# A change to a kernel

A Trainium2 kernel in raw Bass. Each change is traced through the code before it is run; then its result is given, and at the end why.

## The inputs

From the reference program:

~~~python
kernel_name = 'mk_gnn_ffn_d2_gnn_r8_e9f0b8'
~~~

The reference program's inputs, by name, type and shape:

~~~text
x: float32 [6250, 256]
src: int32 [100000]
dst: int32 [100000]
edge_weight: float32 [100000]
L0_gnn_W1: float32 [256, 256]
L0_gnn_al1: float32 [2, 128]
L0_gnn_ar1: float32 [2, 128]
L0_gnn_b1: float32 [2, 128]
L0_gnn_W2: float32 [256, 256]
L0_gnn_al2: float32 [1, 256]
L0_gnn_ar2: float32 [1, 256]
L0_gnn_b2: float32 [1, 256]
L0_ffn_Wg: float32 [256, 8]
L0_ffn_bg: float32 [8]
L0_ffn_W1: float32 [8, 256, 512]
L0_ffn_b1: float32 [8, 512]
L0_ffn_W2: float32 [8, 512, 256]
L0_ffn_b2: float32 [8, 256]
L1_gnn_W1: float32 [256, 256]
L1_gnn_b1: float32 [256]
L1_gnn_W2: float32 [256, 256]
L1_gnn_b2: float32 [256]
L1_gnn_gamma: float32 [256]
L1_gnn_beta: float32 [256]
L1_ffn_Wr: float32 [256, 8]
L1_ffn_br: float32 [8]
L1_ffn_W1: float32 [8, 256, 512]
L1_ffn_b1: float32 [8, 512]
L1_ffn_W2: float32 [8, 512, 256]
L1_ffn_b2: float32 [8, 256]
L1_ffn_gamma: float32 [256]
L1_ffn_beta: float32 [256]
~~~

## The kernel

This version passes the check below. Parts that the changes do not touch are left out, as marked.

~~~python
import concourse.bass as bass
from concourse import mybir
from contextlib import ExitStack
F32 = mybir.dt.float32
BF16 = mybir.dt.bfloat16
I32 = mybir.dt.int32
I16 = mybir.dt.int16
ALU = mybir.AluOpType
ACT = mybir.ActivationFunctionType
AX = mybir.AxisListType
N, D, E = 6250, 256, 100000
HALVES = D // 128
TILE, GROUP_TILES, WIN = 128, 8, 80
GE = TILE * GROUP_TILES
GROUPS = -(-E // GE)
EP = GROUPS * GE
TILES = EP // TILE
NT, CT = 112, 4
CH = NT * CT
CHUNKS = -(-N // CH)
NP = CHUNKS * CH
NA = NP + WIN
PAD_DST = N
UNROLL = 8
PAIR_TILES = 2 * GROUP_TILES
MAX_STEPS = GROUPS + -(-NP // WIN)
LOOPS = (GROUPS - 2) // UNROLL
LONG_LOOPS = -(-(MAX_STEPS - 2) // UNROLL)
# ... lines 29 to 41 left out
BIG = 1.0e30
EXPERTS, HID = 8, 512
HC = HID // 128
# ... lines 45 to 55 stand in the diff
        self.nc, self.name, self.ctx, self.sems = nc, name, ExitStack(), []
    def __enter__(self):
        return self
# ... lines 59 to 64 left out
    def sb(self, name, shape, dt=F32):
        return self.ctx.enter_context(self.nc.sbuf_tensor(f"{self.name}_{name}", shape, dt))
    def ps(self, name, shape, dt=F32):
        return self.ctx.enter_context(self.nc.psum_tensor(f"{self.name}_ps_{name}", shape, dt))
    def sem(self, name):
        self.sems.append(self.nc.alloc_semaphore(f"{self.name}_s_{name}"))
        return self.sems[-1]
    def block(self):
        return self.ctx.enter_context(self.nc.Block())
def make_identity(nc, pool, ident, sem):
    pool.memset(ident[:, :], 0.0).then_inc(sem, 1)
    pool.wait_ge(sem, 1)
    pool.affine_select(out=ident[:, :], in_=ident[:, :], compare_op=ALU.not_equal, fill=1.0, base=0,
                       pattern=[[-1, 128]], channel_multiplier=1).then_inc(sem, 1)
def plan_steps(nc, io, keep, dram):
    with Phase(nc, "plan") as ph:
# ... lines 81 to 87 left out
        last = ph.sb("last", [128, GROUPS], I32)
# ... lines 89 to 120 left out
        loaded, cols_in, iotas, made, stored, tabs, nils, agg_clear = (
            ph.sem(n) for n in ("loaded", "cols_in", "iotas", "made", "stored", "tabs", "nils", "agg_clear"))
        idsem = ph.sem("idsem")
        block = ph.block()
# ... lines 125 to 151 left out
        def _(act):
            act.wait_ge(nils, 1)
            pieces = [(r, min(r + 1280, NODE_ROWS)) for r in range(0, NODE_ROWS, 1280)]
            for lo, hi in pieces:
                act.dma_start(dram["agg"][lo:hi, :].rearrange("(p r) w -> p (r w)", p=128),
                              nil[:, 0:(hi - lo) // 128 * AGG_W]).then_inc(agg_clear, 16)
            for t, w in ((dram["h2"], D + 1), (dram["x2"], D)):
                act.dma_start(t[NP:NODE_ROWS, :].rearrange("(p r) w -> p (r w)", p=128), nil[:, 0:LEAD * w]).then_inc(agg_clear, 16)
            act.wait_ge(agg_clear, 16 * (len(pieces) + 2))
# ... lines 161 to 287 left out
class SecondRows:
# ... lines 289 to 353 left out
    def turn(self, pe, v, k):
# ... lines 355 to 380 left out
    def scale(self, dve, v, k, turn):
        dve.wait_ge(self.agg_in[k], turn * 16 + 16)
        heads_of = self.a[k][:, :].rearrange("p (h w) -> p h w", w=HEAD_W)
        dve.tensor_scalar(self.inv[:, :], heads_of[:, :, HEAD_W - 1], 1e-30, None, ALU.max)
        dve.drain()
        dve.reciprocal(self.inv[:, :], self.inv[:, :])
        dve.drain()
        dve.wait_ge(self.turned2, v + 1)
        for hf in range(HALVES):
            dve.tensor_scalar(self.h[k][:, hf * 128:(hf + 1) * 128], heads_of[:, hf, 0:128], self.inv[:, hf:hf + 1], None, ALU.mult)
        dve.drain().then_inc(self.h_ready2, 1)
    def split(self, dve, v, k):
# ... lines 393 to 405 left out
def edge_walk(nc, keep, dram, name, table, heads, nodes=None):
    H, gat = max(heads, 1), heads > 0
    HW = D // H + 1
    HS = HW + 2 if gat else HW
# ... lines 410 to 414 left out
    with Phase(nc, name) as ph:
        Z = [ph.sb(f"rows{k}", [128, PT, RW]) for k in range(UNROLL // 2)]
        idx = [ph.sb(f"idx{k}", [128, GROUP_TILES], I32) for k in range(UNROLL)]
# ... lines 418 to 428 left out
        if gat:
# ... lines 430 to 456 left out
            X, L = ph.sb("x", [128, 2, H, CT1]), ph.sb("l", [128, 2, H, CT1])
            LOADS = 16 * (2 + 2 + 2 + 2)
            inputs = [ph.sem(f"inputs{k}") for k in range(INS)]
            (cols4, el_turned, ends_ready, ends_turned, ins_ready, ins_turned, max_ready, x_ready, w_ready,
             sp_tick, row_tick) = (ph.sem(n) for n in (
                 "cols4", "el_turned", "ends_ready", "ends_turned", "ins_ready", "ins_turned", "max_ready",
                 "x_ready", "w_ready", "sp_tick", "row_tick"))
        gathered = [ph.sem(f"gathered{k}") for k in range(UNROLL)]
# ... lines 465 to 472 stand in the diff
        AHEAD = 2
        def row_of(eng, v):
            return eng.value_load(keep["seqtab"][0:1, bass.ds(v, 1)], min_val=0, max_val=NODE_ROWS - TILE)
        def pairs_left(eng):
            return eng.value_load(keep["tail"][0:1, 1:2], min_val=LEAST_TAIL // 2, max_val=NODE_TILES // 2)
        def turns(eng):
            return eng.value_load(keep["n0tab"][0:1, STEP_TAB:STEP_TAB + 1], min_val=LOOPS, max_val=LONG_LOOPS)
# ... lines 480 to 483 left out
        if gat:
            @block.sync
            def _(sp):
                def load(p, q):
                    sp.wait_ge(cols4, p + 1)
                    sp.sem_inc(sp_tick, 1)
                    for j in range(2):
# ... lines 491 to 494 left out
                        sp.dma_start(erw[q][:, j, :], er_rows[bass.ds(n0, WIN), :]).then_inc(inputs[q], 16)
                        sp.dma_start(R[q][j * GROUP_TILES * H:(j + 1) * GROUP_TILES * H, :],
                                     dram[f"reset{H}"][bass.ds(g * (GROUP_TILES * H), GROUP_TILES * H), :]) \
                          .then_inc(inputs[q], 16)
# ... lines 499 to 512 stand in the diff
                if node:
                    node.start_sp(sp)
# ... lines 515 to 523 left out
                if node:
# ... lines 525 to 528 left out
                    with sp.Fori(0, left) as i:
# ... lines 530 to 532 left out
                        node.store(sp, i * 2 + (u + 1), 0, row_of(sp, i * 2 + (u + 1)))
                    node.store(sp, left * 2 + u, 1, row_of(sp, left * 2 + u))
                    node.finish_sp(sp, [left + (n * (PAIRS // 2) + 1)] * 2)
# ... lines 536 to 548 stand in the diff
                pool.sem_inc(pool_tick, 1)
                for t in range(GROUP_TILES):
                    pool.indirect_dma_start(
                        out=Z[k // 2][:, k % 2 * GROUP_TILES + t, :], out_offset=None, in_=table,
                        in_offset=bass.IndirectOffsetOnAxis(ap=idx[k][:, t:t + 1], axis=0)).then_inc(gathered[k], 16)
# ... lines 554 to 560 left out
        def _(act):
            def copy_idx(s, k):
                g = group(act, s)
                act.activation(idx[k][:, :], keep["src"][:, bass.ds(g * GROUP_TILES, GROUP_TILES)],
                               ACT.Copy).then_inc(idx_ready, 1)
# ... lines 566 to 573 left out
            def exps(p, q):
# ... lines 575 to 577 left out
                act.activation(W[q][:, :, :], Dd[:, :, :], ACT.Exp, scale=-1.0).then_inc(w_ready, 1)
                act.wait_ge(w_ready, p + 1)
                act.sem_inc(act_tick, 1)
            def scale(s, k, w):
                act.wait_ge(hot0_ready, s + 1)
                act.wait_ge(done8, s + (UNROLL + 1 - HOTS))
                for t in range(GROUP_TILES):
                    col = k % 2 * GROUP_TILES + t
                    last = act.activation(S[k % HOTS][:, H - 1, t, :], S0[k % HOTS][:, t, :], ACT.Copy,
                                          scale=w[:, H - 1, col:col + 1] if gat else weight[k][:, t:t + 1])
                last.then_inc(scaled_ready, 1)
            def window(s, k, started):
# ... lines 590 to 593 left out
                act.activation(wsb[k % 2][:, :], P[k % 2][0:WIN, 0:AW], ACT.Copy).then_inc(win_ready2, 1)
                act.wait_ge(win_ready2, s + 3)
                act.dma_start(agg[bass.ds(n0, WIN), 0:AW], wsb[k % 2][:, :]).then_inc(stored, 16)
# ... lines 597 to 599 left out
            act.wait_ge(consts, 1)
# ... lines 601 to 883 left out
def layer_norm_stats(dve, x, stats, mv):
    for t in range(CT):
        dve.bn_stats(stats[:, t, :], x[:, t, :])
    dve.drain()
    for t in range(CT):
        dve.bn_aggr(mv[:, t, :], stats[:, t, :])
    dve.drain()
    dve.tensor_scalar(mv[:, :, 1:2], mv[:, :, 1:2], LN_EPS, None, ALU.add)
def normalise(dve, out, x, mv, rstd):
    dve.reciprocal(rstd[:, :], mv[:, :, 1])
    dve.drain()
    for t in range(CT):
        dve.tensor_scalar(out[:, t, :], x[:, t, :], mv[:, t, 0:1], rstd[:, t:t + 1], ALU.subtract, ALU.mult)
# ... lines 897 to 908 left out
def chunk_rows(ap, c):
    return ap[bass.ds(c * CH, CH), :].rearrange("(t p) w -> p t w", p=NT)
def attention_rows(nc, io, keep, dram):
    H = 2
    HW = D // H + 1
    HS, AW = HW + 2, D + 2 * H
# ... lines 915 to 929 left out
        stats = ph.sb("stats", [NT, CT, 6])
        mv = ph.sb("mv", [NT, CT, 2])
        rstd = ph.sb("rstd", [NT, CT])
# ... lines 933 to 937 left out
        w_in, augmented, var_ready, std_ready, h_used2, tr_ready = (sems[n] for n in (
            "w_in", "augmented", "var_ready", "std_ready", "h_used2", "tr_ready"))
        tr_used1, hT_ready, z_tiles8, z_copied4, er_done = (sems[n] for n in (
            "tr_used1", "hT_ready", "z_tiles8", "z_copied4", "er_done"))
        h_ready, ones_set, stored2, zeros, tick, ptick = (sems[n] for n in (
            "h_ready", "ones_set", "stored2", "zeros", "tick", "ptick"))
        x_in, store = (sems["x_in0"], sems["x_in1"]), (sems["store0"], sems["store1"])
        block = ph.block()
        TURNS = CHUNKS // 2
# ... lines 947 to 1058 left out
def after_attention(nc, io, keep, dram):
    ident = keep["ident"]
    with Phase(nc, "post") as ph:
# ... lines 1062 to 1065 left out
        before = ph.sb("before", [NT, EXPERTS, EXPERTS])
# ... lines 1067 to 1069 left out
        x1 = [ph.sb(f"x1{k}", [NT, CT, D]) for k in range(2)]
        h = [ph.sb(f"h{k}", [NT, CT, D]) for k in range(2)]
        stats, mv, rstd = ph.sb("stats", [NT, CT, 6]), ph.sb("mv", [NT, CT, 2]), ph.sb("rstd", [NT, CT])
# ... lines 1073 to 1083 left out
        x_in, agg_in, store = (x_in0, x_in1), (agg_in0, agg_in1), (store0, store1)
        block = ph.block()
        TURNS = CHUNKS // 2
# ... lines 1087 to 1115 left out
        def _(act):
            act.wait_ge(w_in, 64)
            def std(c, k, used):
                act.wait_ge(var_ready, c + 1)
                act.activation(mv[:, :, 1:2], mv[:, :, 1:2], ACT.Sqrt).then_inc(std_ready, 1)
                act.wait_ge(tr_ready, c + 1)
                for hf in range(HALVES):
                    last = act.activation(hT[:, hf, :], psT[hf][:, 0:CH], ACT.Copy)
                last.then_inc(hT_ready, 1)
            pipeline(act, (std, 1))
        @block.tensor
        def _(pe):
            pe.wait_ge(w_in, 64)
            def gate(c, k, used):
                pe.wait_ge(hT_ready, c + 1)
# ... lines 1131 to 1140 left out
        def _(dve):
            dve.wait_ge(w_in, 64)
            def residual(c, k, used):
                dve.wait_ge(agg_in[k], used * 16 + 16)
# ... lines 1145 to 1149 left out
                dve.wait_ge(stored2, c + 1)
# ... lines 1151 to 1156 left out
                dve.drain().then_inc(var_ready, 1)
                dve.wait_ge(std_ready, c + 1)
# ... lines 1159 to 1181 left out
def dispatch(nc, io, keep, dram):
    TT = CHUNKS * CT
    with Phase(nc, "disp") as ph:
# ... lines 1185 to 1187 left out
        within = ph.sb("within", [NT, TT, EXPERTS])
        tot = ph.sb("tot", [NT, EXPERTS, TT])
        run = ph.sb("run", [NT, EXPERTS, TT])
        flat1 = ph.sb("flat1", [NT, EXPERTS * TT])
        cnt, cnti = ph.sb("cnt", [NT, EXPERTS]), ph.sb("cnti", [NT, EXPERTS], I32)
        blk, blki = ph.sb("blk", [NT, EXPERTS]), ph.sb("blki", [NT, EXPERTS], I32)
# ... lines 1194 to 1220 stand in the diff
            sp.dma_start(keep["blktab"][:, 0:MAX_BLOCKS], dram["blk"]).then_inc(tab, 16)
            sp.wait_ge(tab, 32)
# ... lines 1223 to 1250 stand in the diff
            pe.wait_ge(iot, 2)
# ... lines 1252 to 1257 stand in the diff
            dve.memset(flat1[:, :], 1.0)
# ... lines 1259 to 1264 stand in the diff
            dve.drain()
            dve.tensor_tensor_scan(run[:, :, :].rearrange("p e t -> p (e t)"), flat1[:, :],
                                   tot[:, :, :].rearrange("p e t -> p (e t)"), 0.0, ALU.mult, ALU.add)
# ... lines 1268 to 1292 left out
            dve.tensor_copy(keep["blktab"][:, MAX_BLOCKS:MAX_BLOCKS + 1], nbh[:, :])
            dve.tensor_scalar(keep["blktab"][:, MAX_BLOCKS + 1:MAX_BLOCKS + 2], nbh[:, :], 1.0, None, ALU.subtract)
# ... lines 1295 to 1297 left out
            dve.tensor_scalar(hi[:, :, :], pos[:, :, :], -float(SLOTS), None, ALU.add)
            dve.drain()
# ... lines 1300 to 1317 stand in the diff
    with Phase(nc, "exp") as ph:
        W1 = [ph.sb(f"w1{k}", [128, HALVES, HID]) for k in range(2)]
# ... lines 1320 to 1324 left out
        g = [ph.sb(f"g{k}", [128, HC, BLOCK]) for k in range(2)]
        y = [ph.sb(f"y{k}", [128, BT, D]) for k in range(2)]
# ... lines 1327 to 1335 stand in the diff
        pair = ph.sem("pair")
        block = ph.block()
        LOADS = 4 * 16
        def turns(eng):
            return eng.value_load(keep["blktab"][0:1, MAX_BLOCKS:MAX_BLOCKS + 1], min_val=1, max_val=MAX_BLOCKS // 2)
        def all_but_one(eng):
            return eng.value_load(keep["blktab"][0:1, MAX_BLOCKS + 1:MAX_BLOCKS + 2], min_val=1,
                                  max_val=MAX_BLOCKS // 2 - 1)
        def ahead(eng, front, back):
            m = all_but_one(eng)
            front(0, 0, 0)
            with eng.Fori(0, m) as i:
                back(i * 2, 0, i, lambda: front(i * 2 + 1, 1, i))
                back(i * 2 + 1, 1, i, lambda: front(i * 2 + 2, 0, i + 1))
            back(m * 2, 0, m, lambda: front(m * 2 + 1, 1, m))
# ... lines 1351 to 1362 stand in the diff
                sp.sem_inc(tick, 1)
                for to, ap in ((W1, io["ffn_W1"][one, :, :].rearrange("o (k p) n -> p (o k) n", p=128)),
                               (W2, io["ffn_W2"][one, :, :].rearrange("o (k p) n -> p (o k) n", p=128)),
                               (b1, io["ffn_b1"][one, :, :].rearrange("o p k -> (o p) k")),
# ... lines 1367 to 1386 stand in the diff
                for k in range(2):
                    b = i * 2 + k
                    for hc in range(HC):
                        act.wait_ge(hid_done, b * HC + (hc + 1))
                        act.activation(g[k][:, hc, :], psH[hc % 2][:, 0:BLOCK], ACT.Gelu, bias=b1[k][:, hc:hc + 1]) \
                           .then_inc(g_ready, 1)
        @block.tensor
# ... lines 1394 to 1400 stand in the diff
                                            h[k][:, t, hf * 128:(hf + 1) * 128], ident[:, :])
                last.then_inc(tr_done, 1)
            def products(b, k, turn, next_transposes):
                def down(hc):
                    pe.wait_ge(g_ready, b * HC + (hc + 1))
# ... lines 1406 to 1409 left out
                pe.wait_ge(ins[k], turn * LOADS + LOADS)
                pe.wait_ge(hT_ready, b + 1)
                for hc in range(HC):
# ... lines 1413 to 1415 left out
                    last.then_inc(hid_done, 1)
# ... lines 1417 to 1421 left out
                down(HC - 1).then_inc(y_done, 1)
            ahead(pe, transposes, products)
# ... lines 1424 to 1439 stand in the diff
                dve.wait_ge(y_ready, b + 1)
                dve.sem_inc(psy_used2, 1)
                dve.sem_inc(block_used2, 1)
            ahead(dve, copy, rows)
def combine(nc, io, keep, dram):
    with Phase(nc, "comb") as ph:
        x1 = [ph.sb(f"x1{k}", [NT, CT, D]) for k in range(2)]
        ya = [ph.sb(f"ya{k}", [NT, 2, CT, D]) for k in range(2)]
# ... lines 1448 to 1519 stand in the diff
    ident, acc, agg, table = keep["ident"], keep["acc"], dram["agg"], dram["h2"]
    with Phase(nc, "walk3") as ph:
        Z = [ph.sb(f"rows{k}", [128, PT, HW]) for k in range(PAIRS)]
        idx = [ph.sb(f"idx{k}", [128, GROUP_TILES], I32) for k in range(UNROLL)]
# ... lines 1524 to 1532 left out
        gathered = [ph.sem(f"gathered{k}") for k in range(UNROLL)]
        (idx_ready, local_ready, hot0_ready, hot_ready, scaled_ready, done8, win_ready2, stored, consts, pool_tick,
         act_tick, pe_tick, dve_tick, sp_tick) = (ph.sem(n) for n in (
# ... lines 1536 to 1544 left out
        h2, x2, x3, h3 = ([ph.sb(f"n_{n}{k}", [TILE, D]) for k in range(2)] for n in ("h2_", "x2_", "x3_", "h3_"))
# ... lines 1546 to 1550 left out
        y_ready1, beta_rows = ph.sem("n_y_ready1"), ph.sem("n_beta_rows")
        stats = ph.sb("n_stats", [TILE, 6])
        mv1, mv2 = ph.sb("n_mv1", [TILE, 2]), [ph.sb(f"n_mv2{k}", [TILE, 2]) for k in range(2)]
        rstd, rstd3, shift = (ph.sb("n_" + n, [TILE, 1]) for n in ("rstd", "rstd3", "shift"))
        psA, psH, psRX, psT = (ph.ps("n_" + n, [128, 512]) for n in ("mean", "hid", "rows", "t"))
        psR, psX = psRX[:, 0:D], psRX[:, D:2 * D]
        agg_in, rows_in, x_landed, h_landed = ([ph.sem(f"n_{n}{k}") for k in range(2)]
                                               for n in ("agg_in", "rows_in", "x_landed", "h_landed"))
        (w_in, mean_ready2, mean_turned1, meanT_ready1, hid_done1, g_ready1, msg_done2, var1, std1, x3_ready2, var2,
         std2, norm_ready, h3_ready2, turned2, acc_done1) = (ph.sem("n_" + n) for n in (
             "w_in", "mean_ready2", "mean_turned1", "meanT_ready1", "hid_done1", "g_ready1", "msg_done2", "var1",
             "std1", "x3_ready2", "var2", "std2", "norm_ready", "h3_ready2", "turned2", "acc_done1"))
        block = ph.block()
        def row_of(eng, v):
            return eng.value_load(keep["seqtab"][0:1, bass.ds(v, 1)], min_val=0, max_val=NODE_ROWS - TILE)
        def turns(eng):
            return (eng.value_load(keep["n0tab"][0:1, STEP_TAB:STEP_TAB + 1], min_val=LOOPS, max_val=LONG_LOOPS),
                    eng.value_load(keep["n0tab"][0:1, STEP_TAB + 1:STEP_TAB + 2], min_val=LOOPS - 1,
                                   max_val=LONG_LOOPS - 1))
# ... lines 1570 to 1594 left out
        def _(sp):
# ... lines 1596 to 1605 left out
            def nodes(base, half, c, on):
                k = c % 2
                if on[0]:
                    row = bass.ds(row_of(sp, base + c), TILE)
# ... lines 1610 to 1616 left out
                if on[2]:
                    row = bass.ds(row_of(sp, base + (c - 2)), TILE)
# ... lines 1619 to 1621 left out
                if on[3]:
                    row = bass.ds(row_of(sp, base + (c - 3)), TILE)
# ... lines 1624 to 1626 left out
            def pair(base, half, c, turn, on, ahead):
# ... lines 1628 to 1642 left out
            def gather(s, k):
                pool.wait_ge(done8, s + 1)
                pool.wait_ge(idx_ready, s + 1)
                pool.sem_inc(pool_tick, 1)
                for t in range(GROUP_TILES):
                    pool.indirect_dma_start(
                        out=Z[k // 2][:, k % 2 * GROUP_TILES + t, :], out_offset=None, in_=table,
                        in_offset=bass.IndirectOffsetOnAxis(ap=idx[k][:, t:t + 1], axis=0)).then_inc(gathered[k], 16)
# ... lines 1651 to 1667 left out
            def scale(s, k):
                act.wait_ge(hot0_ready, s + 1)
                act.wait_ge(done8, s + (UNROLL + 1 - HOTS))
                for t in range(GROUP_TILES):
                    last = act.activation(S[k % HOTS][:, t, :], S0[k % HOTS][:, t, :], ACT.Copy,
                                          scale=weight[k][:, t:t + 1])
                last.then_inc(scaled_ready, 1)
# ... lines 1675 to 1929 left out
        before = ph.sb("before", [1, EXPERTS, EXPERTS])
        iot = ph.sb("iota", [1, EXPERTS])
# ... lines 1932 to 1938 left out
        ps = ph.ps("lg", [128, 512])
        w_in, mean_ready, logits, e_in, e_out, w2, bc = (ph.sem(n) for n in (
            "w_in", "mean_ready", "logits", "e_in", "e_out", "w2", "bc"))
        block = ph.block()
        @block.sync
        def _(sp):
            for t, a in ((Wr[:, :, :], io["Wr"].rearrange("(k p) n -> p k n", p=128)), (br[:, :], io["br"]),
                         (before[:, :, :], io["before"][0:1]), (iot[:, :], io["iota8"])):
                sp.dma_start(t, a).then_inc(w_in, 16)
            sp.wait_ge(w_in, 64)
        @block.tensor
        def _(pe):
            pe.wait_ge(w_in, 64)
            pe.wait_ge(mean_ready, 1)
            for hf in range(HALVES):
                last = pe.matmul(ps[0:1, 0:EXPERTS], mean[:, hf:hf + 1], Wr[:, hf, :], start=hf == 0, stop=hf == 1)
            last.then_inc(logits, 1)
            pe.wait_ge(w2, 1)
            pe.matmul(ps[:, 64:66], ones[:, :], tw[:, :], start=True, stop=True).then_inc(bc, 1)
        @block.scalar
        def _(act):
            for n in range(3):
                act.wait_ge(e_in, n + 1)
                w = EXPERTS if n < 2 else 2
                act.activation((ex if n < 2 else tw)[:, 0:w], (sc if n < 2 else tw)[:, 0:w], ACT.Exp).then_inc(e_out, 1)
# ... lines 1964 to 2022 left out
def batch_ffn(nc, io, keep, dram, out):
    acc = keep["acc"]
    FT = 4
# ... lines 2026 to 2028 left out
    with Phase(nc, "ffn") as ph:
# ... lines 2030 to 2041 left out
        stats, mv, rstd = ph.sb("stats", [128, FT, 6]), ph.sb("mv", [128, FT, 2]), ph.sb("rstd", [128, FT])
# ... lines 2043 to 2048 left out
        rows_in, store = (rows_in0, rows_in1), (store0, store1)
        block = ph.block()
# ... lines 2051 to 2120 left out
        def _(pe):
            pe.sem_inc(g_used2, 2)
            pe.wait_ge(scaled, 1)
            def up(c, u, tiles):
# ... lines 2125 to 2128 left out
                last.then_inc(hid_done, 1)
            def down(c, u, tiles):
                q, hc = divmod(u, HC)
                pe.wait_ge(g_ready, c * UNITS + (u + 1))
# ... lines 2133 to 2146 left out
        def _(dve):
# ... lines 2148 to 2156 left out
            def finish(c, k, used, tiles):
                wide = [128, tiles, D]
# ... lines 2159 to 2170 left out
                dve.drain().then_inc(var_ready, 1)
                dve.wait_ge(std_ready, c + 1)
# ... lines 2173 to 2176 left out
                dve.wait_ge(stored2, c + 1)
# ... lines 2178 to 2184 left out
def program(nc, io, out):
    def scratch(name, shape, dt=F32):
        return nc.dram_tensor(name, shape, dt).ap()
    dram = {
        "n0": scratch("step_n0", [1, STEP_TAB], I32), "g": scratch("step_group", [1, STEP_TAB], I32),
        "n0f": scratch("step_n0f", [1, STEP_TAB]), "reset1": scratch("seg_reset", [TILES, TILE + 1]), "reset2": scratch("seg_reset_twice", [2 * TILES, TILE + 1]), "rr": scratch("tile_reset", [GROUPS, 4 * GROUP_TILES]),
        "dst16": scratch("dst16", [GROUPS, GE], I16),
        "z2": scratch("z_two_heads", [NP, AGG_W + 4]), "er2": scratch("er_two_heads", [NA, 6], BF16),
# ... lines 2193 to 2199 stand in the diff
    with Phase(nc, "keep") as kp:
        keep = {
            "ident": kp.sb("ident", [128, 128]), "src": kp.sb("src", [128, TILES], I32),
            "ew": kp.sb("ew", [128, TILES]), "dst": kp.sb("dst", [128, TILES]),
            "winx": kp.sb("winx", [128, WIN]), "n0tab": kp.sb("n0tab", [1, STEP_TAB + 2], I32),
            "gtab": kp.sb("gtab", [1, STEP_TAB], I32), "minus_n0B": kp.sb("minus_n0B", [128, STEP_TAB]),
# ... lines 2206 to 2212 stand in the diff
            "rows1": lambda: attention_rows(nc, io, keep, dram),
            "walk1": lambda: edge_walk(nc, keep, dram, "walk1", dram["z2"], 2, lambda ph: SecondRows(ph, io, keep, dram)),
# ... lines 2215 to 2238 left out
    before = np.tril(np.ones((EXPERTS, EXPERTS), np.float32), -1)
# ... lines 2240 to 2274 left out
~~~

## The check

Each version is built for the chip and then run in the instruction-level simulator with its race detector on. The run must end, and the outputs must be finite and agree with the reference within bounds. A version can fail by a data race, a semaphore race, a deadlock, NaN or inf, wrong values, a read of memory that it has not written, or a refusal by the build. The simulator fills memory that was never written with NaN and refuses most reads of bytes that still belong to an earlier tile.

## Change 1, to the kernel above

~~~diff
--- before.py
+++ after.py
@@ -45,11 +45,8 @@
 LN_EPS = 1e-5
 BLOCK = 256
 MAX_BLOCKS = (2 * NP + EXPERTS * (BLOCK - 1)) // BLOCK
-LEAST_BLOCKS = 2 * NP // BLOCK
 SLOTS = MAX_BLOCKS * BLOCK
-TAIL_ROWS = (SLOTS - LEAST_BLOCKS * BLOCK) // 128
-CLEAR_ROWS = 2 * -(-SLOTS // (2 * GROUPS))
-SLOTS_CLEARED = (LONG_LOOPS * UNROLL + 6) * CLEAR_ROWS
+SLOT_COLS = SLOTS // 128
 CAPACITY = float(-(-N * 5 // (4 * EXPERTS)))
 class Phase:
     def __init__(self, nc, name):
@@ -465,8 +462,6 @@
         (idx_ready, local_ready, hot0_ready, hot_ready, scaled_ready, done8, win_ready2, stored, consts, pool_tick, act_tick, pe_tick, dve_tick) = (
             ph.sem(n) for n in ("idx_ready", "local_ready", "hot0_ready", "hot_ready", "scaled_ready", "done8", "win_ready2", "stored", "consts",
                                 "pool_tick", "act_tick", "pe_tick", "dve_tick"))
-        if name == "walk1":
-            clear, cleared, filled = ph.sb("clear", [128, TAIL_ROWS * D]), ph.sem("cleared"), ph.sem("filled")
         node = nodes(ph) if nodes else None
         block = ph.block()
         PAIRS = UNROLL // 2
@@ -499,14 +494,6 @@
                         sp.dma_start(rr[q][:, :, :, j, :],
                                      dram["rr"][one, :].rearrange("o (c h t) -> o c h t", c=2, h=2)[:, :, 0:H, :]) \
                           .then_inc(inputs[q], 16)
-                        if name == "walk1":
-                            sp.dma_start(dram["hs"][bass.ds((p * 2 + j) * CLEAR_ROWS, CLEAR_ROWS), :]
-                                         .rearrange("(p r) w -> p (r w)", r=2),
-                                         clear[0:CLEAR_ROWS // 2, 0:2 * D]).then_inc(filled, 16)
-                if name == "walk1":
-                    sp.wait_ge(cleared, 1)
-                    sp.dma_start(dram["ys"][LEAST_BLOCKS * BLOCK:SLOTS, :].rearrange("(p r) w -> p (r w)", p=128),
-                                 clear[:, 0:TAIL_ROWS * D]).then_inc(filled, 16)
                 n = turns(sp)
                 for p in range(AHEAD + 1):
                     load(p, p)
@@ -536,13 +523,8 @@
                 for p in range(AHEAD):
                     sp.wait_ge(inputs[(1 + p) % INS], n * LOADS + LOADS)
                 sp.sem_inc(sp_tick, 1)
-                if name == "walk1":
-                    sp.wait_ge(filled, n * (16 * UNROLL) + (48 + 32 * AHEAD))
-                    sp.sem_inc(sp_tick, 1)
         @block.gpsimd
         def _(pool):
-            if name == "walk1":
-                pool.memset(clear[:, :], 0.0).then_inc(cleared, 1)
             def gather(s, k):
                 pool.wait_ge(done8, s + 1)
                 pool.wait_ge(idx_ready, s + 1)
@@ -1194,27 +1176,25 @@
         upto, bend, off = (ph.sb(n, [NT, EXPERTS]) for n in ("upto", "bend", "off"))
         pos = ph.sb("pos", [NT, TT, EXPERTS])
         hi = ph.sb("hi", [NT, TT, EXPERTS])
-        slot = ph.sb("slot", [NT, 2, TT])
+        slot, sloti = ph.sb("slot", [NT, TT, 2]), ph.sb("sloti", [NT, TT, 2], I32)
+        col, coli, row = ph.sb("col", [NT, TT, 2]), ph.sb("coli", [NT, TT, 2], I32), ph.sb("row", [NT, TT, 2])
+        tok, toki = ph.sb("tok", [NT, TT, 2]), ph.sb("toki", [NT, TT, 2], I32)
+        line, linei = ph.sb("line", [NT, 128]), ph.sb("linei", [NT, 128], I32)
+        trash, trashi = ph.sb("trash", [128, 1]), ph.sb("trashi", [128, 1], I32)
+        PER = 2 * CT
+        is_row = [ph.sb(f"is_row{k}", [NT, PER, 128]) for k in range(2)]
+        is_col = [ph.sb(f"is_col{k}", [NT, PER, SLOT_COLS]) for k in range(2)]
+        who, second, pad = (ph.sb(n, [128, SLOT_COLS]) for n in ("who", "second", "pad"))
         lane, lanef = ph.sb("lane", [NT, 1], I32), ph.sb("lanef", [NT, 1])
         ecmp, ecnt, ecnti = ph.sb("ecmp", [NT, EXPERTS]), ph.sb("ecnt", [NT, 1]), ph.sb("ecnti", [NT, 1], I32)
         nbi, nbh = ph.sb("nbi", [1, 1], I32), ph.sb("nbh", [1, 1], I32)
-        rows = [ph.sb(f"rows{k}", [NT, CT, D]) for k in range(2)]
-        idx = [ph.sb(f"idx{k}", [NT, 2 * CT], I32) for k in range(2)]
-        psW, psS = ph.ps("within", [NT, 512]), ph.ps("tot", [NT, 512])
-        names = "tri_in counted slots rows_in0 rows_in1 scattered0 scattered1 idx_ready sent2 tick tab iot ptick".split()
-        (tri_in, counted, slots, rows_in0, rows_in1, scattered0, scattered1, idx_ready, sent2, tick, tab, iot,
-         ptick) = (ph.sem(n) for n in names)
-        rows_in, scattered = (rows_in0, rows_in1), (scattered0, scattered1)
+        psW, psS, psL = ph.ps("within", [NT, 512]), ph.ps("tot", [NT, 512]), ph.ps("list", [128, 512])
+        names = "tri_in counted slots split rows_made cols_made listed2 tab iot consts tick".split()
+        tri_in, counted, slots, split, rows_made, cols_made, listed2, tab, iot, consts, tick = (ph.sem(n) for n in names)
         block = ph.block()
-        TURNS = CHUNKS // 2
         @block.sync
         def _(sp):
             sp.dma_start(tri[:, :], io["upper"]).then_inc(tri_in, 16)
-            with sp.Fori(0, TURNS) as i:
-                for k in range(2):
-                    sp.wait_ge(sent2, i * 2 + (k + 1))
-                    sp.sem_inc(tick, 1)
-                    sp.dma_start(rows[k][:, :, :], chunk_rows(dram["h"], i * 2 + k)).then_inc(rows_in[k], 16)
             sp.wait_ge(slots, 1)
             sp.dma_start(dram["blk"].rearrange("o (p c) -> (o p) c", c=1), ecnti[0:MAX_BLOCKS, :]).then_inc(tab, 16)
             sp.wait_ge(tab, 16)
@@ -1223,28 +1203,18 @@
         @block.gpsimd
         def _(pool):
             pool.iota(lane[:, :], pattern=[[0, 1]], base=0, channel_multiplier=1).then_inc(iot, 1)
-            pool.wait_ge(slots, 1)
-            with pool.Fori(0, TURNS) as i:
-                for k in range(2):
-                    pool.wait_ge(rows_in[k], i * 16 + 16)
-                    pool.wait_ge(idx_ready, i * 2 + (k + 1))
-                    pool.sem_inc(ptick, 1)
-                    for q in range(2):
-                        for t in range(CT):
-                            pool.indirect_dma_start(
-                                out=dram["hs"], out_offset=bass.IndirectOffsetOnAxis(
-                                    ap=idx[k][:, q * CT + t:q * CT + t + 1], axis=0),
-                                in_=rows[k][:, t, :], in_offset=None, bounds_check=SLOTS - 1, oob_is_err=False) \
-                                .then_inc(scattered[k], 16)
-            for k in range(2):
-                pool.wait_ge(scattered[k], 16 * 2 * CT * TURNS)
-        @block.scalar
-        def _(act):
-            act.sem_inc(sent2, 2)
-            with act.Fori(0, TURNS) as i:
-                for k in range(2):
-                    act.wait_ge(scattered[k], i * (16 * 2 * CT) + 16 * 2 * CT)
-                    act.sem_inc(sent2, 1)
+            pool.iota(toki[:, :, :], pattern=[[NT, TT], [NP, 2]], base=1, channel_multiplier=1)
+            pool.iota(linei[:, :], pattern=[[1, 128]], base=0, channel_multiplier=0)
+            pool.iota(trashi[:, :], pattern=[[0, 1]], base=2 * NP + 1, channel_multiplier=1)
+            pool.drain().then_inc(consts, 1)
+            pool.wait_ge(split, 1)
+            for c in range(CHUNKS):
+                if c >= 2:
+                    pool.wait_ge(listed2, c - 1)
+                wide = [NT, PER, 128]
+                pool.tensor_tensor(is_row[c % 2][:, :, :], line[:, :].unsqueeze(1).to_broadcast(wide),
+                                   row[:, c * CT:(c + 1) * CT, :].rearrange("p t q -> p (t q)").unsqueeze(2).to_broadcast(wide),
+                                   ALU.is_equal).then_inc(rows_made, 1)
         @block.tensor
         def _(pe):
             pe.wait_ge(tri_in, 16)
@@ -1252,6 +1222,13 @@
             flat = mask[:, :, :].rearrange("p t e -> p (t e)")
             pe.matmul(psW[:, 0:TT * EXPERTS], tri[:, :], flat, start=True, stop=True)
             pe.matmul(psS[:, 0:TT * EXPERTS], ones[:, :], flat, start=True, stop=True).then_inc(counted, 1)
+            for c in range(CHUNKS):
+                pe.wait_ge(rows_made, c + 1)
+                pe.wait_ge(cols_made, c + 1)
+                for u in range(PER):
+                    last = pe.matmul(psL[:, 0:SLOT_COLS], is_row[c % 2][:, u, :], is_col[c % 2][:, u, :],
+                                     start=c == 0 and u == 0, stop=c == CHUNKS - 1 and u == PER - 1)
+                last.then_inc(listed2, 1)
         @block.vector
         def _(dve):
             dve.memset(ones[:, :], 1.0)
@@ -1259,6 +1236,11 @@
             dve.drain().then_inc(iot, 1)
             dve.wait_ge(iot, 2)
             dve.tensor_copy(lanef[:, :], lane[:, :])
+            dve.wait_ge(consts, 1)
+            dve.tensor_copy(tok[:, :, :], toki[:, :, :])
+            dve.tensor_copy(line[:, :], linei[:, :])
+            dve.tensor_copy(trash[:, :], trashi[:, :])
+            dve.memset(keep["rows_of"][:, SLOT_COLS:SLOT_COLS + 4], 0.0)
             dve.wait_ge(counted, 1)
             dve.tensor_copy(tot[:, :, :], psS[:, 0:TT * EXPERTS].rearrange("p (t e) -> p e t", e=EXPERTS))
             dve.tensor_copy(within[:, :, :], psW[:, 0:TT * EXPERTS].rearrange("p (t e) -> p t e", e=EXPERTS))
@@ -1300,18 +1282,42 @@
             dve.tensor_tensor(pos[:, :, :], pos[:, :, :], mask[:, :, :], ALU.mult)
             dve.tensor_tensor(hi[:, :, :], hi[:, :, :], mask[:, :, :], ALU.mult)
             dve.drain()
-            dve.tensor_reduce(slot[:, 0, :], pos[:, :, :], axis=AX.X, op=ALU.max)
-            dve.tensor_reduce(slot[:, 1, :], hi[:, :, :], axis=AX.X, op=ALU.min)
-            dve.drain()
-            dve.tensor_scalar(slot[:, 1, :], slot[:, 1, :], float(SLOTS), None, ALU.add)
-            dve.drain()
-            dve.tensor_copy(keep["slot"][:, :, :], slot[:, :, :])
+            dve.tensor_reduce(slot[:, :, 0], pos[:, :, :], axis=AX.X, op=ALU.max)
+            dve.tensor_reduce(slot[:, :, 1], hi[:, :, :], axis=AX.X, op=ALU.min)
             dve.drain().then_inc(slots, 1)
-            with dve.Fori(0, TURNS) as i:
-                for k in range(2):
-                    dve.wait_ge(sent2, i * 2 + (k + 1))
-                    dve.tensor_copy(idx[k][:, :].rearrange("p (q t) -> p q t", q=2),
-                                    keep["slot"][:, :, bass.ds((i * 2 + k) * CT, CT)]).then_inc(idx_ready, 1)
+            dve.tensor_scalar(slot[:, :, 1], slot[:, :, 1], float(SLOTS), None, ALU.add)
+            dve.drain()
+            dve.tensor_copy(sloti[:, :, :], slot[:, :, :])
+            dve.drain()
+            dve.tensor_scalar(coli[:, :, :], sloti[:, :, :], 7, None, ALU.arith_shift_right)
+            dve.drain()
+            dve.tensor_copy(col[:, :, :], coli[:, :, :])
+            dve.drain()
+            dve.scalar_tensor_tensor(row[:, :, :], col[:, :, :], -128.0, slot[:, :, :], ALU.mult, ALU.add)
+            dve.drain().then_inc(split, 1)
+            for c in range(CHUNKS):
+                if c >= 2:
+                    dve.wait_ge(listed2, c - 1)
+                for u in range(PER):
+                    t, q = c * CT + u // 2, u % 2
+                    last = dve.tensor_scalar(is_col[c % 2][:, u, :], line[:, 0:SLOT_COLS], col[:, t, q:q + 1], tok[:, t, q:q + 1],
+                                             ALU.is_equal, ALU.mult)
+                last.then_inc(cols_made, 1)
+            dve.wait_ge(listed2, CHUNKS)
+            dve.tensor_copy(who[:, :], psL[:, 0:SLOT_COLS])
+            dve.drain()
+            dve.tensor_scalar(pad[:, :], who[:, :], 0.5, trash[:, 0:1], ALU.is_lt, ALU.mult)
+            dve.tensor_scalar(second[:, :], who[:, :], NP + 0.5, float(NP), ALU.is_gt, ALU.mult)
+            dve.tensor_scalar(who[:, :], who[:, :], 1.0, None, ALU.subtract)
+            dve.drain()
+            dve.tensor_tensor(pad[:, :], pad[:, :], who[:, :], ALU.add)
+            dve.tensor_tensor(second[:, :], who[:, :], second[:, :], ALU.subtract)
+            dve.drain()
+            dve.tensor_copy(keep["home"][:, 0:SLOT_COLS], pad[:, :])
+            dve.tensor_scalar(second[:, :], second[:, :], 0.0, None, ALU.max)
+            dve.drain()
+            dve.tensor_copy(keep["rows_of"][:, 0:SLOT_COLS], second[:, :])
+            dve.drain()
 def experts(nc, io, keep, dram):
     ident = keep["ident"]
     BT = BLOCK // 128
@@ -1327,9 +1333,11 @@
         psT = ph.ps("t", [128, 512])
         psH = [ph.ps(f"hid{k}", [128, 512]) for k in range(2)]
         psY = [[ph.ps(f"y{k}{t}", [128, 512]) for t in range(BT)] for k in range(2)]
-        names = ("in0 in1 tr_done hT_ready hid_done g_ready y_done y_ready store0 store1 stored2 block_used2 "
+        idx = [ph.sb(f"idx{k}", [128, BT], I32) for k in range(2)]
+        home = [ph.sb(f"home{k}", [128, BT], I32) for k in range(2)]
+        names = ("in0 in1 tr_done hT_ready hid_done g_ready y_done y_ready store0 store1 block_used2 "
                  "psy_used2 tick").split()
-        (in0, in1, tr_done, hT_ready, hid_done, g_ready, y_done, y_ready, store0, store1, stored2, block_used2,
+        (in0, in1, tr_done, hT_ready, hid_done, g_ready, y_done, y_ready, store0, store1, block_used2,
          psy_used2, tick) = (ph.sem(n) for n in names)
         ins, store = (in0, in1), (store0, store1)
         rows_in, h_used2 = [ph.sem(f"rows_in{k}") for k in range(2)], ph.sem("h_used2")
@@ -1351,12 +1359,7 @@
             back(m * 2 + 1, 1, m, lambda: None)
         @block.sync
         def _(sp):
-            def load_rows(b, k, turn):
-                sp.wait_ge(h_used2, b + 1)
-                sp.sem_inc(tick, 1)
-                sp.dma_start(h[k][:, :, :], dram["hs"][bass.ds(b * BLOCK, BLOCK), :]
-                             .rearrange("(t p) w -> p t w", p=128)).then_inc(rows_in[k], 16)
-            def load_weights(b, k, turn, next_rows):
+            def load_weights(b, k):
                 e = sp.value_load(keep["blktab"][0:1, bass.ds(b, 1)], min_val=0, max_val=EXPERTS - 1)
                 one = bass.ds(e, 1)
                 sp.wait_ge(block_used2, b + 1)
@@ -1367,20 +1370,33 @@
                                (b2, io["ffn_b2"][one, :].to_broadcast([128, D]))):
                     t = to[k]
                     sp.dma_start(t[:, :, :] if len(t.shape) == 3 else t[:, :], ap).then_inc(ins[k], 16)
-                next_rows()
-            ahead(sp, load_rows, load_weights)
+            with sp.Fori(0, turns(sp)) as i:
+                for k in range(2):
+                    load_weights(i * 2 + k, k)
         @block.gpsimd
         def _(pool):
-            pool.sem_inc(stored2, 2)
-            with pool.Fori(0, turns(pool)) as i:
-                for k in range(2):
-                    b = i * 2 + k
-                    pool.wait_ge(y_ready, b + 1)
-                    pool.sem_inc(pair, 1)
-                    pool.dma_start(dram["ys"][bass.ds(b * BLOCK, BLOCK), :].rearrange("(t p) w -> p t w", p=128),
-                                   y[k][:, :, :]).then_inc(store[k], 16)
-                    pool.wait_ge(store[k], i * 16 + 16)
-                    pool.sem_inc(stored2, 1)
+            for k in range(2):
+                pool.sem_inc(store[k], 16 * BT)
+            def gather(b, k, turn):
+                pool.wait_ge(h_used2, b + 1)
+                pool.sem_inc(pair, 1)
+                for t in range(BT):
+                    pool.indirect_dma_start(
+                        out=h[k][:, t, :], out_offset=None, in_=dram["h"],
+                        in_offset=bass.IndirectOffsetOnAxis(ap=idx[k][:, t:t + 1], axis=0)).then_inc(rows_in[k], 16)
+            def scatter(b, k, turn, next_gather):
+                next_gather()
+                pool.wait_ge(y_ready, b + 1)
+                pool.sem_inc(pair, 1)
+                for t in range(BT):
+                    pool.indirect_dma_start(
+                        out=dram["ys"], out_offset=bass.IndirectOffsetOnAxis(ap=home[k][:, t:t + 1], axis=0),
+                        in_=y[k][:, t, :], in_offset=None).then_inc(store[k], 16)
+            ahead(pool, gather, scatter)
+            m = all_but_one(pool)
+            for k in range(2):
+                pool.wait_ge(store[k], m * (16 * BT) + 2 * 16 * BT)
+                pool.sem_inc(pair, 1)
         @block.scalar
         def _(act):
             with act.Fori(0, turns(act)) as i:
@@ -1394,7 +1410,7 @@
         def _(pe):
             pe.sem_inc(block_used2, 2)
             def transposes(b, k, turn):
-                pe.wait_ge(rows_in[k], turn * 16 + 16)
+                pe.wait_ge(rows_in[k], turn * (16 * BT) + 16 * BT)
                 for hf in range(HALVES):
                     for t in range(BT):
                         last = pe.transpose(psT[:, hf * BLOCK + t * 128:hf * BLOCK + (t + 1) * 128],
@@ -1424,16 +1440,19 @@
         @block.vector
         def _(dve):
             dve.sem_inc(psy_used2, 2)
-            dve.sem_inc(h_used2, 2)
+            for k in range(2):
+                dve.tensor_copy(idx[k][:, :], keep["rows_of"][:, k * BT:(k + 1) * BT])
+            dve.drain().then_inc(h_used2, 2)
             def copy(b, k, turn):
                 dve.wait_ge(tr_done, b + 1)
                 dve.tensor_copy(hT[k][:, :, :], psT[:, :].rearrange("p (h n) -> p h n", h=HALVES)) \
                    .then_inc(hT_ready, 1)
-                dve.sem_inc(h_used2, 1)
+                dve.tensor_copy(idx[k][:, :], keep["rows_of"][:, bass.ds((b + 2) * BT, BT)]).then_inc(h_used2, 1)
             def rows(b, k, turn, next_copy):
                 next_copy()
                 dve.wait_ge(y_done, b + 1)
-                dve.wait_ge(stored2, b + 1)
+                dve.wait_ge(store[k], turn * (16 * BT) + 16 * BT)
+                dve.tensor_copy(home[k][:, :], keep["home"][:, bass.ds(b * BT, BT)])
                 for t in range(BT):
                     last = dve.tensor_tensor(y[k][:, t, :], psY[k][t][:, 0:D], b2[k][:, :], ALU.add)
                 last.then_inc(y_ready, 1)
@@ -1448,72 +1467,73 @@
         x2 = [ph.sb(f"x2{k}", [NT, CT, D]) for k in range(2)]
         h2 = [ph.sb(f"h2{k}", [NT, CT, D + 1]) for k in range(2)]
         y = ph.sb("y", [NT, CT, D])
-        idx = [ph.sb(f"idx{k}", [NT, 2 * CT], I32) for k in range(2)]
-        stats, mv, rstd = ph.sb("stats", [NT, CT, 6]), ph.sb("mv", [NT, CT, 2]), ph.sb("rstd", [NT, CT])
-        names = ("x1_in0 x1_in1 y_in0 y_in1 idx_ready used2 var_ready std_ready h2_ready store0 store1 stored2 tick "
-                 "ptick atick").split()
-        (x1_in0, x1_in1, y_in0, y_in1, idx_ready, used2, var_ready, std_ready, h2_ready, store0, store1, stored2,
-         tick, ptick, atick) = (ph.sem(n) for n in names)
-        x1_in, y_in, store = (x1_in0, x1_in1), (y_in0, y_in1), (store0, store1)
+        stats, rstd = ph.sb("stats", [NT, CT, 6]), ph.sb("rstd", [NT, CT])
+        mv = [ph.sb(f"mv{k}", [NT, CT, 2]) for k in range(2)]
+        names = ("x1_in0 x1_in1 y_in0 y_in1 used2 x2_ready var_ready std_ready h2_ready x2_store0 x2_store1 h2_store0 "
+                 "h2_store1 tick ptick atick").split()
+        (x1_in0, x1_in1, y_in0, y_in1, used2, x2_ready, var_ready, std_ready, h2_ready, x2_store0, x2_store1, h2_store0,
+         h2_store1, tick, ptick, atick) = (ph.sem(n) for n in names)
+        x1_in, y_in, x2_store, h2_store = (x1_in0, x1_in1), (y_in0, y_in1), (x2_store0, x2_store1), (h2_store0, h2_store1)
         block = ph.block()
         TURNS = CHUNKS // 2
         @block.sync
         def _(sp):
-            sp.sem_inc(stored2, 2)
-            with sp.Fori(0, TURNS) as i:
-                for k in range(2):
-                    sp.wait_ge(h2_ready, i * 2 + (k + 1))
-                    sp.sem_inc(tick, 1)
-                    sp.dma_start(chunk_rows(dram["x2"], i * 2 + k), x2[k][:, :, :]).then_inc(store[k], 16)
-                    sp.dma_start(chunk_rows(dram["h2"], i * 2 + k), h2[k][:, :, :]).then_inc(store[k], 16)
-                    sp.wait_ge(store[k], i * 32 + 32)
-                    sp.sem_inc(stored2, 1)
+            for k in range(2):
+                sp.sem_inc(x2_store[k], 16)
+                sp.sem_inc(h2_store[k], 16)
+            def put_x2(c, k, used):
+                sp.wait_ge(x2_ready, c + 1)
+                sp.sem_inc(tick, 1)
+                sp.dma_start(chunk_rows(dram["x2"], c), x2[k][:, :, :]).then_inc(x2_store[k], 16)
+            def put_h2(c, k, used):
+                sp.wait_ge(h2_ready, c + 1)
+                sp.sem_inc(tick, 1)
+                sp.dma_start(chunk_rows(dram["h2"], c), h2[k][:, :, :]).then_inc(h2_store[k], 16)
+            pipeline(sp, (put_x2, 1), (put_h2, 0))
+            for k in range(2):
+                sp.wait_ge(x2_store[k], 16 * TURNS + 16)
+                sp.wait_ge(h2_store[k], 16 * TURNS + 16)
         @block.gpsimd
         def _(pool):
             with pool.Fori(0, TURNS) as i:
                 for k in range(2):
-                    pool.wait_ge(used2, i * 2 + (k + 1))
-                    pool.wait_ge(idx_ready, i * 2 + (k + 1))
+                    c = i * 2 + k
+                    pool.wait_ge(used2, c + 1)
                     pool.sem_inc(ptick, 1)
                     for q in range(2):
-                        for t in range(CT):
-                            pool.indirect_dma_start(
-                                out=ya[k][:, q, t, :], out_offset=None, in_=dram["ys"],
-                                in_offset=bass.IndirectOffsetOnAxis(ap=idx[k][:, q * CT + t:q * CT + t + 1], axis=0),
-                                bounds_check=SLOTS - 1, oob_is_err=False).then_inc(y_in[k], 16)
+                        pool.dma_start(ya[k][:, q, :, :], chunk_rows(dram["ys"][q * NP:(q + 1) * NP, :], c)).then_inc(y_in[k], 16)
         @block.scalar
         def _(act):
             def load(c, k, used):
                 act.wait_ge(used2, c + 1)
                 act.sem_inc(atick, 1)
                 act.dma_start(x1[k][:, :, :], chunk_rows(dram["x1"], c)).then_inc(x1_in[k], 16)
-                act.activation(idx[k][:, :].rearrange("p (q t) -> p q t", q=2),
-                               keep["slot"][:, :, bass.ds(c * CT, CT)], ACT.Copy).then_inc(idx_ready, 1)
             def std(c, k, used):
                 act.wait_ge(var_ready, c + 1)
-                act.activation(mv[:, :, 1:2], mv[:, :, 1:2], ACT.Sqrt).then_inc(std_ready, 1)
+                act.activation(mv[k][:, :, 1:2], mv[k][:, :, 1:2], ACT.Sqrt).then_inc(std_ready, 1)
             pipeline(act, (load, 1), (std, 0))
         @block.vector
         def _(dve):
             dve.sem_inc(used2, 2)
             for k in range(2):
                 dve.memset(h2[k][:, :, D:D + 1], 1.0)
-            with dve.Fori(0, TURNS) as i:
-                for k in range(2):
-                    c = i * 2 + k
-                    dve.wait_ge(x1_in[k], i * 16 + 16)
-                    dve.wait_ge(y_in[k], i * (16 * 2 * CT) + 16 * 2 * CT)
-                    dve.wait_ge(stored2, c + 1)
-                    dve.tensor_tensor(y[:, :, :], ya[k][:, 0, :, :], ya[k][:, 1, :, :], ALU.add)
-                    dve.drain()
-                    dve.tensor_tensor(x2[k][:, :, :], y[:, :, :], x1[k][:, :, :], ALU.add)
-                    dve.drain()
-                    dve.sem_inc(used2, 1)
-                    layer_norm_stats(dve, x2[k], stats, mv)
-                    dve.drain().then_inc(var_ready, 1)
-                    dve.wait_ge(std_ready, c + 1)
-                    normalise(dve, h2[k][:, :, 0:D], x2[k], mv, rstd)
-                    dve.drain().then_inc(h2_ready, 1)
+            def add(c, k, used):
+                dve.wait_ge(y_in[k], used * 32 + 32)
+                dve.tensor_tensor(y[:, :, :], ya[k][:, 0, :, :], ya[k][:, 1, :, :], ALU.add)
+                dve.drain()
+                dve.wait_ge(x1_in[k], used * 16 + 16)
+                dve.wait_ge(x2_store[k], used * 16 + 16)
+                dve.tensor_tensor(x2[k][:, :, :], y[:, :, :], x1[k][:, :, :], ALU.add)
+                dve.drain().then_inc(x2_ready, 1)
+                dve.sem_inc(used2, 1)
+                layer_norm_stats(dve, x2[k], stats, mv[k])
+                dve.drain().then_inc(var_ready, 1)
+            def scale(c, k, used):
+                dve.wait_ge(std_ready, c + 1)
+                dve.wait_ge(h2_store[k], used * 16 + 16)
+                normalise(dve, h2[k][:, :, 0:D], x2[k], mv[k], rstd)
+                dve.drain().then_inc(h2_ready, 1)
+            pipeline(dve, (add, 1), (scale, 0))
 def mean_walk(nc, io, keep, dram):
     HW, PT = D + 1, PAIR_TILES
     PAIRS, HOTS, LOCAL_AHEAD = UNROLL // 2, 4, 4
@@ -2193,7 +2213,7 @@
         "z1": scratch("z_one_head", [NODE_ROWS, D + 3]), "er1": scratch("er_one_head", [NODE_ROWS, 3], BF16),
         "agg": scratch("agg", [NODE_ROWS + WIN, AGG_W]),
         "x1": scratch("x1", [NP, D]), "x2": scratch("x2", [NODE_ROWS, D]), "h2": scratch("h2", [NODE_ROWS, D + 1]),
-        "h": scratch("h", [NP, D]), "hs": scratch("h_slots", [SLOTS_CLEARED, D]), "ys": scratch("y_slots", [SLOTS, D]),
+        "h": scratch("h", [NP, D]), "ys": scratch("y_tokens", [2 * NP + 128, D]),
         "blk": scratch("block_expert", [1, MAX_BLOCKS], I32),
         "x3": scratch("x3", [NODE_ROWS, D]), "h3": scratch("h3", [NODE_ROWS, D]),
     }
@@ -2206,7 +2226,8 @@
             "nodeB": kp.sb("nodeB", [128, STEP_TAB]), "carry": kp.sb("carry", [128, STEP_TAB]),
             "seqtab": kp.sb("seqtab", [1, MAX_UNITS], I32), "tail": kp.sb("tail", [1, 2], I32), "expert": kp.sb("expert", [1, 2], I32),
             "expert_w": kp.sb("expert_w", [128, 2]), "mask": kp.sb("mask", [NT, CHUNKS * CT, EXPERTS]),
-            "slot": kp.sb("slot", [NT, 2, CHUNKS * CT], I32), "blktab": kp.sb("blktab", [1, MAX_BLOCKS + 2], I32),
+            "rows_of": kp.sb("rows_of", [128, SLOT_COLS + 4], I32), "home": kp.sb("home", [128, SLOT_COLS + 4], I32),
+            "blktab": kp.sb("blktab", [1, MAX_BLOCKS + 2], I32),
         }
         steps = {
             "plan": lambda: plan_steps(nc, io, keep, dram),
~~~

### Trace

1. The hunks in order.
 - Constants: `LEAST_BLOCKS`, `TAIL_ROWS`, `CLEAR_ROWS` and `SLOTS_CLEARED` go; `SLOT_COLS = SLOTS // 128` comes.
 - Walk1: `clear`, `cleared`, `filled` and their DMAs, memset and waits go.
 - Dispatch, allocations: `slot` becomes [NT, TT, 2]; `sloti, col, row, tok, line, trash, is_row, is_col, who, second, pad` and bank `psL` are new; the row buffers and scatter semaphores go.
 - Dispatch, engines: Pool iotas and `is_row`; PE lists into `psL`; DVE splits slots, makes `is_col` and fills `keep["rows_of"]` and `keep["home"]`.
 - Experts: `idx`, `home`; Pool gathers from `dram["h"]` and scatters to `dram["ys"]`; SP loads weights only; `store` starts at 32.
 - Combine: plain loads of `ys`, `mv` doubled, separate `x2_store` and `h2_store`, pipelined stages.
 - Program: `hs` gone, `ys` is [2 * NP + 128, D], `keep["slot"]` replaced.

2. Sizes. CH = 448, CHUNKS = 14, NP = 6272, TT = 56. MAX_BLOCKS = 14584 // 256 = 56, SLOTS = 14336, SLOT_COLS = 112. `ys` has 12672 rows.

3. Walk1. Does any wait outlive its producer? The `filled` wait, the `cleared` wait and both producers leave together. `hs`, which the clear protected, has no printed reader left. The old padding slots needed zeros; step 8 checks what replaces them.

4. Iotas. `toki` = 1 + p + 112t + 6272q. `chunk_rows` uses "(t p)", so a token in global tile t is row 112t + p, and the two agree. `trashi` = 12545 + p. `pool.drain().then_inc(consts, 1)` precedes `dve.wait_ge(consts, 1)`, so the DVE copies read finished data. All values stay below 2^24 and are exact in fp32.

5. The split. `slot[:, :, 0]` and `slot[:, :, 1]` are reduced, then drained; 1 has SLOTS added and is drained again before `sloti`. Shift by 7 on int32 gives columns 0 to 111, and `row` = slot − 128·col gives 0 to 127. Each dependent pair has a drain between. That matters because the Trainium skill's VectorE page says program order alone does not protect a same-engine read after write. `split` is raised on the final drain, after `line` was also written, so Pool's two inputs exist.

6. Double buffers. At c = 0 and 1 there is no wait. At c = 2 both makers wait `listed2` >= 1, raised after chunk 0's eight matmuls. At c = 13 they wait 12, raised after chunk 11, the last user of buffer 1. PE waits `rows_made` and `cols_made` at c + 1. No cycle: PE chunk 0 needs only the unguarded first trips. `listed2` has one producer.

7. PE list. Stationary [112, 128], moving [112, 112], output `psL[:, 0:112]`: 448 bytes, one bank, 128 partitions. `start` is set only at c = 0, u = 0 and `psL` is a tensor apart from `psW` and `psS`, so nothing clears its bits midway. Each (row, column) receives at most one nonzero token. DVE reads it only after `dve.wait_ge(listed2, CHUNKS)`. Are Pool operands legal? All three are in SBUF; whether an `is_equal` elementwise op is accepted there, the Trainium skill does not say.

8. Decoding. For first-choice token 0: `who` = 1, `pad` = 0, `second` = 0; then `who` = 0, home = 0, source row 0. For q = 1, token 6271: `who` = 12544, source 12543 − 6272 = 6271, home 12543. For padding: `who` = 0, home = 12545 + p − 1 = 12544 + p, at most 12671, inside `ys`; source max(−1, 0) = 0. `who` is decremented after its two readers are issued, with no wait or drain between; the drain precedes the next use. Padding reads a written row of `h`, so no NaN arises from the missing zero fill.

9. Table tails. Pairs number at most 28, so b reaches 55. `home` is read at columns 110 to 111, both written. `rows_of` is read at (b + 2)·2 = 114 to 115; `dve.memset(keep["rows_of"][:, SLOT_COLS:SLOT_COLS + 4], 0.0)` wrote 112 to 115. Closed.

10. Gather. `h_used2` starts at 2 after both `idx` buffers are drained. Gather b waits b + 1. Each turn adds 32 to `rows_in[k]`, and PE waits turn·32 + 32. Could a later gather fill that count? Gather 2 needs the increment from `copy(0)`, which follows `tr_done`, which follows PE's full wait. So one pair of transfers is in flight per semaphore. The same chain protects `idx[k]` and `h[k]` against reuse.

11. Scatter. `store[k]` starts at 32. Turn 0 on DVE waits 32; turn 1 waits 64, met only by both scatters of turn 0, since turn 1's scatters need `y_ready` after that wait. `home[k]` is rewritten after the same wait. At the end m·32 + 64 equals 32 + 32(m + 1). The Trainium skill's DMA page does say to dedicate a DMA semaphore and that it must be 0 at first DMA use. Here it is 32 or, in combine, 16. The increments are each ordered with their waits, so arithmetic is sound; whether the build enforces the zero start is not shown, and this stays a residual risk.

12. Order among engines. Pool does gather 0, gather 1, scatter 0, gather 2, scatter 1; DVE does copy 0, copy 1, rows 0; PE does transposes 0, then products 0 around transposes 1. Gather 2 needs `copy(0)`, already past. The last back call has no front. SP needs only `block_used2`. No cycle.

13. Do scatters collide? Real homes are unique. Within one DMA trash rows differ by partition. Across two DMAs they can coincide: if slots (p, col 2b) and (p, col 2b + 1) are both padding, both write row 12544 + p, and nothing orders the two, nor blocks b and b + 1. The DMA page states that two DMAs on one queue are unordered. The overlap is thus real at address level whenever an expert's last block has more than 128 empty slots or an unused block completes a pair. No one reads rows from 12544 up: combine slices `ys[q*NP:(q+1)*NP]`. Values cannot suffer. A detector that compares resolved indirect addresses could still report it. The old code kept eight scatters to `hs` in flight without a wait, so whole-tensor treatment of such scatters was not fatal there.

14. Combine, counts. `y_in[k]` gets 32 per turn and is waited at used·32 + 32. Stores: 16 initially plus 7·16 = 128, the final wait. `used2` starts at 2 and Pool's load c needs `add(c - 2)`.

15. Combine, order. The body of `pipeline` is left out; its use with (load, 1), (std, 0) indicates the first stage one chunk ahead. DVE: add 0, add 1, scale 0, add 2, scale 1. SP: x2 0, x2 1, h2 0, x2 2. ACT: load 0, load 1, std 0, load 2. `add(2)` needs the x2 store of chunk 0, already issued; `scale(0)` needs `std(0)`, which needs `add(0)`. No cycle. `mv[k]` and `x2[k]` are reused at add(c + 2), after `scale(c)` and its drain. `y`, `stats` and `rstd` have a drain between reuse. `h2` column D is set once and never overwritten by `normalise`.

16. Coverage of `ys`. Every one of the 6272 tokens has two slots, all inside the used blocks, so all 12544 read rows are written, and the final `store` waits close the phase before combine reads.

17. Weighing. Data, counts and lifetimes close. The leading risk is the unordered writes to shared trash rows (B), then the nonzero-start DMA semaphores and the Pool comparison (H). The riskiest read, `rows_of` two blocks ahead, is closed by its memset. Since the colliding rows are never read and unordered indirect scatters already passed, the forecast is a pass with a real race risk.

Verdict before the run: it passes the check (chance of passing: 66 in 100).

### Result

The version was refused by the build.

~~~text
AssertionError: tensor_tensor on nc.gpsimd: is_equal with in0 dt.float32, in1 dt.float32 and out dt.float32 has no Pool-engine datapath: with a floating-point out the Pool engine runs only pow, or add, subtract and mult on floating-point inputs (neuron-cc: NCC_IBIR766 "the Pool engine only supports pow/add/subtract/mult for float TensorTensor", or NCC_IXCG966 / NCC_IXCG083 when in0 is a 32- or 64-bit integer); use nc.vector.tensor_tensor
  line 2248, in program: steps[name]()
  line 2238, in <lambda>: "dispatch": lambda: dispatch(nc, io, keep, dram),
  line 1203, in dispatch: @block.gpsimd
  line 1215, in _: pool.tensor_tensor(is_row[c % 2][:, :, :], line[:, :].unsqueeze(1).to_broadcast(wide),
~~~

## Why change 1 failed

Another version passed the same check. Against the failing version (the hunks that bear on the fault; 6 others are left out):

~~~diff
--- before.py
+++ after.py
@@ -1189,8 +1189,8 @@
         ecmp, ecnt, ecnti = ph.sb("ecmp", [NT, EXPERTS]), ph.sb("ecnt", [NT, 1]), ph.sb("ecnti", [NT, 1], I32)
         nbi, nbh = ph.sb("nbi", [1, 1], I32), ph.sb("nbh", [1, 1], I32)
         psW, psS, psL = ph.ps("within", [NT, 512]), ph.ps("tot", [NT, 512]), ph.ps("list", [128, 512])
-        names = "tri_in counted slots split rows_made cols_made listed2 tab iot consts tick".split()
-        tri_in, counted, slots, split, rows_made, cols_made, listed2, tab, iot, consts, tick = (ph.sem(n) for n in names)
+        names = "tri_in counted slots made listed2 tab iot consts tick".split()
+        tri_in, counted, slots, made, listed2, tab, iot, consts, tick = (ph.sem(n) for n in names)
         block = ph.block()
         @block.sync
         def _(sp):
@@ -1205,16 +1205,8 @@
             pool.iota(lane[:, :], pattern=[[0, 1]], base=0, channel_multiplier=1).then_inc(iot, 1)
             pool.iota(toki[:, :, :], pattern=[[NT, TT], [NP, 2]], base=1, channel_multiplier=1)
             pool.iota(linei[:, :], pattern=[[1, 128]], base=0, channel_multiplier=0)
-            pool.iota(trashi[:, :], pattern=[[0, 1]], base=2 * NP + 1, channel_multiplier=1)
+            pool.iota(trashi[:, :], pattern=[[128, SLOT_COLS + 4]], base=2 * NP + 1, channel_multiplier=1)
             pool.drain().then_inc(consts, 1)
-            pool.wait_ge(split, 1)
-            for c in range(CHUNKS):
-                if c >= 2:
-                    pool.wait_ge(listed2, c - 1)
-                wide = [NT, PER, 128]
-                pool.tensor_tensor(is_row[c % 2][:, :, :], line[:, :].unsqueeze(1).to_broadcast(wide),
-                                   row[:, c * CT:(c + 1) * CT, :].rearrange("p t q -> p (t q)").unsqueeze(2).to_broadcast(wide),
-                                   ALU.is_equal).then_inc(rows_made, 1)
         @block.tensor
         def _(pe):
             pe.wait_ge(tri_in, 16)
@@ -1223,8 +1215,7 @@
             pe.matmul(psW[:, 0:TT * EXPERTS], tri[:, :], flat, start=True, stop=True)
             pe.matmul(psS[:, 0:TT * EXPERTS], ones[:, :], flat, start=True, stop=True).then_inc(counted, 1)
             for c in range(CHUNKS):
-                pe.wait_ge(rows_made, c + 1)
-                pe.wait_ge(cols_made, c + 1)
+                pe.wait_ge(made, c + 1)
                 for u in range(PER):
                     last = pe.matmul(psL[:, 0:SLOT_COLS], is_row[c % 2][:, u, :], is_col[c % 2][:, u, :],
                                      start=c == 0 and u == 0, stop=c == CHUNKS - 1 and u == PER - 1)
@@ -1294,19 +1285,23 @@
             dve.tensor_copy(col[:, :, :], coli[:, :, :])
             dve.drain()
             dve.scalar_tensor_tensor(row[:, :, :], col[:, :, :], -128.0, slot[:, :, :], ALU.mult, ALU.add)
-            dve.drain().then_inc(split, 1)
+            dve.drain()
             for c in range(CHUNKS):
                 if c >= 2:
                     dve.wait_ge(listed2, c - 1)
+                wide = [NT, PER, 128]
+                dve.tensor_tensor(is_row[c % 2][:, :, :], line[:, :].unsqueeze(1).to_broadcast(wide),
+                                  row[:, c * CT:(c + 1) * CT, :].rearrange("p t q -> p (t q)").unsqueeze(2).to_broadcast(wide),
+                                  ALU.is_equal)
                 for u in range(PER):
                     t, q = c * CT + u // 2, u % 2
                     last = dve.tensor_scalar(is_col[c % 2][:, u, :], line[:, 0:SLOT_COLS], col[:, t, q:q + 1], tok[:, t, q:q + 1],
                                              ALU.is_equal, ALU.mult)
-                last.then_inc(cols_made, 1)
+                last.then_inc(made, 1)
             dve.wait_ge(listed2, CHUNKS)
             dve.tensor_copy(who[:, :], psL[:, 0:SLOT_COLS])
             dve.drain()
-            dve.tensor_scalar(pad[:, :], who[:, :], 0.5, trash[:, 0:1], ALU.is_lt, ALU.mult)
+            dve.scalar_tensor_tensor(pad[:, :], who[:, :], 0.5, trash[:, 0:SLOT_COLS], ALU.is_lt, ALU.mult)
             dve.tensor_scalar(second[:, :], who[:, :], NP + 0.5, float(NP), ALU.is_gt, ALU.mult)
             dve.tensor_scalar(who[:, :], who[:, :], 1.0, None, ALU.subtract)
             dve.drain()
~~~

The build stops in `dispatch` at `pool.tensor_tensor(is_row[c % 2][:, :, :], ...)`. Its two inputs are `line` and `row`, and its output is `is_row`. All three come from `ph.sb` without a dtype, so they are F32, and the operator is `ALU.is_equal`.

The deciding rule is in the message. With a floating-point output, the Pool engine runs only pow, or add, subtract and mult on floating-point inputs. A comparison of two float tensors has no Pool datapath. The assertion fires as the instruction is built, so no semaphore, count or address plays a part.

The repair removes the Pool loop and issues the same comparison as `dve.tensor_tensor(is_row[c % 2][:, :, :], ...)`, which is the engine the message recommends. DVE now makes both factors. `made` therefore replaces `split`, `rows_made` and `cols_made`: `dve.drain()` stands where `split` was raised, and PE waits `pe.wait_ge(made, c + 1)`. The guard `dve.wait_ge(listed2, c - 1)` already stood on DVE and now covers both buffers. This cures the fault, because the unsupported operation is gone from Pool.

On a chip. The build refuses this version, so no program exists and nothing reaches a chip.

The trace in hindsight. Step 7 reached the line and asked the right question, "Are Pool operands legal?". It answered only for memory ("All three are in SBUF") and left the operator open with "the Trainium skill does not say". Step 17 then ranked it behind the shared trash rows and forecast a pass. The printed code showed which case to check: F32 defaults in `sb`, `ALU.is_equal`, and a `tensor_tensor` on `pool`. The dtype limit itself comes from the message.

Step 13's address overlap is real arithmetic, but no run shows a race there (not run). The passing version does not have it: `pattern=[[128, SLOT_COLS + 4]]` gives each column its own trash rows. Step 13 also undercounts the old scatters. With two buffers, up to sixteen could be outstanding, and their valid slots were distinct, so they were no evidence about writes to one row.

Step 11's worry about a nonzero DMA semaphore start is not what the build refused. The hunks shown of the passing version do not touch `sp.sem_inc(x2_store[k], 16)` in `combine`.

To carry over. When a change puts an elementwise `tensor_tensor` on the Pool engine, check the operator together with the input and output dtypes, besides the memory. With a floating-point output, the message allows only pow, or add, subtract and mult on floating-point inputs.
